# A change to a kernel

A Trainium2 kernel in raw Bass. Each change is traced through the code before it is run; then its result is given, and at the end why.

## The inputs

From the reference program:

~~~python
kernel_name = 'mk_seq_preln_d1_jaxref_r2_746ca2'
~~~

The reference program's inputs, by name, type and shape:

~~~text
L0_attn_x: float32 [8, 1024, 512]
L0_attn_w_qkv: float32 [512, 1536]
L0_attn_wo: float32 [512, 512]
L0_attn_lambda_q1: float32 [32]
L0_attn_lambda_q2: float32 [32]
L0_attn_lambda_k1: float32 [32]
L0_attn_lambda_k2: float32 [32]
L0_attn_norm_w: float32 [16, 32]
L0_ffn_fast_b: float32 [16, 16]
L0_ffn_w_fc: float32 [2048, 512]
L0_ffn_w_proj: float32 [512, 2048]
L0_ffn_u: float32 [2048, 16]
L0_ffn_v: float32 [16, 512]
L0_ffn_gate: float32 []
~~~

## The kernel

This version passes the check below. Parts that the changes do not touch are left out, as marked.

~~~python
import numpy as np
import concourse.bass as bass
from concourse import mybir
from contextlib import ExitStack
F32 = mybir.dt.float32
FR = mybir.dt.float32r
BF16 = mybir.dt.bfloat16
I32 = mybir.dt.int32
ALU = mybir.AluOpType
ACT = mybir.ActivationFunctionType
AX = mybir.AxisListType
B, S, E, H, HD = 8, 1024, 512, 16, 32
HID, RANK = 2048, 16
NP = H // 2
G = 16 * NP
SCALE = float(1.0 / np.sqrt(np.float32(HD)))
LAMBDA_INIT = 0.8
SAFE, TINY = 41.0, 2.0 ** -10
RING, NPB = 2, 4
NPAIR = B * NP
NSLOT = 16 * NPAIR
NC = 2 * B
NB2 = B * S // 512
TILES = (0, 4, 1, 5, 2, 6, 3, 7)
PIECES = {0: (0, 0, 6), 1: (0, 6, 12), 2: (1, 0, 8), 3: (1, 8, 12), 4: (2, 0, 6), 5: (2, 6, 12)}
TILE_BANK = (6, 7, 6)
ORDER = ((0, 1, 8, 2, 3, 9, 4, 5, 10, 6, 7, 11), (0, 1, 8, 2, 3, 4, 5, 6, 7, 9, 10, 11))
TERNARY = (0, 2, 3, 4)
STG = 8
ROWS = 50
def n_half(gg, c):
    return 2 * gg + c + 1
def pe_adds(P, j):
    return P >= NPAIR - NP
def n_add(P, j, t):
    left = 2 * (P - NPAIR + NP) + j
    return (2 * P + j) * 7 - max(left, 0) + max(t, 1)
def probabilities_read(e, s_add, s_sum, f):
    P, j, t = f // 16, (f // 8) % 2, f % 8
    if t == 7 and pe_adds(P, j):
        e.wait_ge(s_sum, 2 * P + j + 1)
    else:
        e.wait_ge(s_add, n_add(P, j, t))
def sum_bank(P, j):
    return 3 if 2 * P + j == 2 * NPAIR - 1 else 7
def tile_of(m):
    return 2 * m if m < 4 else 2 * (m - 4) + 1
def kind_of(T):
    C, i = divmod(T, 12)
    return C, ORDER[C % 2 if C >= 2 else 0][i]
def turned(P):
    return min(12 + P, 4 * NC)
def part_of(P):
    return (P // 4 + 3, P % 4) if P // 4 + 3 < NC else None
def build(nc, x, wqkv, wo, lq1, lq2, lk1, lk2, norm_w, fast_b, w_fc, w_proj, u, v, gate, out):
    x2d = nc.dram_tensor("x2_scratch", [B * S, E], F32, kind="Internal").ap()
    qsc = nc.dram_tensor("q_scratch", [2, 4, 8, 2, 16, S], F32, kind="Internal").ap()
    ksc = nc.dram_tensor("k_scratch", [2, 4, 8, 2, 16, S], F32, kind="Internal").ap()
    vsc = nc.dram_tensor("v_scratch", [2, NP, 128, 8, 64], F32, kind="Internal").ap()
    out_rows = out.rearrange("b s e -> (b s) e")
    with ExitStack() as top:
        ps = top.enter_context(nc.psum_tensor("ps", [128, 8, 512], F32))
        def sem(name):
            return top.enter_context(nc.semaphore(name))
        def sbuf(ctx, name, shape, dt=F32):
            return ctx.enter_context(nc.sbuf_tensor(name, shape, dt))
        ident = sbuf(top, "ident", [128, 128])
        small = sbuf(top, "small", [128, 64])
        ind = sbuf(top, "ind", [128, 8])
# ... lines 70 to 75 left out
        with ExitStack() as al:
            wf = sbuf(al, "wf", [128, 2, HID])
            ta = sbuf(al, "ta", [128, HID])
            tt = sbuf(al, "tt", [128, HID])
            tT = sbuf(al, "tT", [128, 4, HID], FR)
            tP = sbuf(al, "tP", [128, 16, E], FR)
# ... lines 82 to 125 left out
        kst = sbuf(g1, "kst", [128, RING, 2, S], FR)
# ... lines 127 to 132 left out
        on = sbuf(g1, "on", [128, E])
# ... lines 134 to 164 left out
        s_pool, s_cst, s_wh, s_wl, s_woh, s_wol, s_lame, s_lamv = (
            sem(n) for n in ("s_pool", "s_cst", "s_wh", "s_wl", "s_woh", "s_wol", "s_lame", "s_lamv"))
        s_lnv, s_lna = sem("s_lnv"), sem("s_lna")
        s_pst, s_pnv, s_pap, s_pta = (sem(n) for n in ("s_pst", "s_pnv", "s_pap", "s_pta"))
# ... lines 169 to 171 left out
        s_sc, s_exp, s_add, s_pv, s_gpe, s_gdve = (
            sem(n) for n in ("s_sc", "s_exp", "s_add", "s_pv", "s_gpe", "s_gdve"))
        s_sum, s_rln, s_rex, s_pt, s_ot, s_tr, s_raw, s_osq, s_ssq, s_rmln, s_rmex, s_on, s_oth, s_otl, s_owo, s_x2v = (
            sem(n) for n in ("s_sum", "s_rln", "s_rex", "s_pt", "s_ot", "s_tr", "s_raw", "s_osq", "s_ssq", "s_rmln",
                             "s_rmex", "s_on", "s_oth", "s_otl", "s_owo", "s_x2v"))
        s_scl, s_lru = sem("s_scl"), sem("s_lru")
        s_abs, s_tern, s_ttr, s_tt, s_w2p, s_w2a, s_w2v, s_vta, s_vtv, s_prow = (
            sem(n) for n in ("s_abs", "s_tern", "s_ttr", "s_tt", "s_w2p", "s_w2a", "s_w2v", "s_vta", "s_vtv", "s_prow"))
        s_yt, s_yh, s_yl, s_zp, s_za, s_zv, s_up, s_rb, s_sb, s_hh, s_hl, s_dn, s_dfin, s_fo, s_res = (
            sem(n) for n in ("s_yt", "s_yh", "s_yl", "s_zp", "s_za", "s_zv", "s_up", "s_rb", "s_sb", "s_hh", "s_hl",
                             "s_dn", "s_dfin", "s_fo", "s_res"))
        def stage(Q):
            return stp[:, (Q + 6) % STG] if Q < 16 else stg[:, Q % 2]
        def stored(e, Q):
            if Q < 16:
                e.wait_ge(s_stp[Q % STG], 32 * (Q // STG + 1))
            else:
                e.wait_ge(s_stg[Q % 2], 32 * (Q // 2 - 7))
# ... lines 190 to 194 left out
        def x_chunk(C):
            return x[C // 2, (C % 2) * 512:(C % 2) * 512 + 512, :].rearrange("(t p) e -> p t e", p=128)
        def wf_part(i, a):
            sc, col = (scf, 4 * i + a) if i < 4 else (scp, i - 4)
            return sc, col, slice(a * 512, a * 512 + 512)
        def gpsimd_program(e):
            e.memset(ident[:], 0.0).then_inc(s_pool, 1)
            e.memset(ind[:], 1.0).then_inc(s_pool, 1)
            e.memset(eps5, 1e-5).then_inc(s_pool, 1)
            e.memset(eps6, 1e-6).then_inc(s_pool, 1)
            e.wait_ge(s_pool, 4)
            e.affine_select(out=ident[:], in_=ident[:], compare_op=ALU.not_equal, fill=1.0, base=0,
                            pattern=[[-1, 128]], channel_multiplier=1).then_inc(s_pool, 1)
            e.affine_select(out=ind[:], in_=ind[:], compare_op=ALU.is_ge, fill=0.0, base=0, pattern=[[-16, 8]],
                            channel_multiplier=1).then_inc(s_pool, 1)
            e.wait_ge(s_pool, 6)
            e.affine_select(out=ind[:], in_=ind[:], compare_op=ALU.is_ge, fill=0.0, base=15, pattern=[[16, 8]],
                            channel_multiplier=-1).then_inc(s_pool, 1)
            for r in range(2):
                e.wait_ge(s_vsg[r], 16 * 2 * NC)
            e.memset(fba[:], 0.0).then_inc(s_pool, 1)
            e.memset(vrep[:], 0.0).then_inc(s_pool, 1)
            e.wait_ge(s_sum, 2 * NPAIR)
            e.memset(on1[:], 1.0).then_inc(s_pool, 1)
        def sync_x(e, C):
            if C:
                e.wait_ge(s_xt, 4 * C)
            e.dma_start(xin[:], x_chunk(C)).then_inc(s_x, 16)
        def sync_part(e, P):
            C, st = part_of(P)
            e.wait_ge(s_xt, turned(P) + 1)
            e.dma_start(xin[:, st, :], x_chunk(C + 1)[:, st, :]).then_inc(s_xp[st], 16)
        def sync_store_qk(e, b, c, i):
            m, Q = TILES[i], (2 * b + c) * 8 + i
            sc = (qsc if m < 4 else ksc)[b % 2, m % 4]
            e.wait_ge(s_qh, Q + 1)
            e.wait_ge(s_ql, Q + 1)
            if c == 0 and b >= 2:
                last = (b - 2) * NP + 2 * (m % 4)
                e.wait_ge(s_ring[last % 2], 128 * (last // 2 + 1))
                e.wait_ge(s_ring[(last + 1) % 2], 128 * ((last + 1) // 2 + 1))
            for part in range(2):
                e.dma_start(sc[:, part, :, c * 512:(c + 1) * 512], stage(Q)[:, part, :].bitcast(F32)) \
                    .then_inc(s_stp[Q % STG] if Q < 16 else s_stg[Q % 2], 16)
        def sync_store_v(e, b, c, st):
            t, V = 4 * c + st, (2 * b + c) * 4 + st
            e.wait_ge(s_v, V + 1)
            if b >= 2 and t in (0, 4):
                last = (b - 1) * NP - 1
                for r in range(RING):
                    e.wait_ge((s_vb if t else s_va)[r], 16 * ((last - 1 + (last - 1 + r) % 2) // 2 + 1))
            e.dma_start(vsc[b % 2, :, :, t, :].rearrange("q p d -> p q d"),
                        vsg[:, V % 2, :].rearrange("p (q d) -> p q d", q=NP)).then_inc(s_vsg[V % 2], 16)
        def sync_store(e, T):
            C, i = kind_of(T)
            if i < 8:
                sync_store_qk(e, C // 2, C % 2, i)
            else:
                sync_store_v(e, C // 2, C % 2, i - 8)
        def sync_load_qk(e, P):
            b, q = divmod(P, NP)
            r, tile, s0 = P % RING, q // 2, 4 * (q % 2)
            for m in (tile, tile + 4):
                stored(e, 2 * b * 8 + tile_of(m))
                stored(e, (2 * b + 1) * 8 + tile_of(m))
            if P >= RING:
                e.wait_ge(s_sc, n_half(16 * (P - RING) + 15, 1))
                e.wait_ge(s_shift[r], 64 * (P // RING))
            else:
                e.wait_ge(s_cst, 4)
            for dst, sc, both, again in ((qst, qsc, 0, 32), (kst, ksc, 16, 0)):
                for hh in range(2):
                    rows = sc[b % 2, tile, s0 + 2 * hh:s0 + 2 * hh + 2]
                    r0, r1 = 64 * hh + both, 64 * hh + again
                    e.dma_start(dst[r0:r0 + 32, r, :, :].bitcast(F32), rows.rearrange("j c d s -> (c d) j s")) \
                        .then_inc(s_ring[r], 16)
                    e.dma_start(dst[r1:r1 + 16, r, :, :].bitcast(F32), rows[:, 0].rearrange("j d s -> d j s")) \
                        .then_inc(s_ring[r], 16)
        def sync_load_v(e, P, half):
            b, q = divmod(P, NP)
            r, t0 = P % RING, 4 * half
            V = (2 * b + half) * 4 + 3
            e.wait_ge(s_vsg[1], 16 * (V // 2 + 1))
            e.wait_ge(s_vsg[0], 16 * ((V - 1) // 2 + 1))
            if P >= RING:
                e.wait_ge(s_pv, 16 * (P - RING) + 16)
            e.dma_start(vst[:, r, t0:t0 + 4, :], vsc[b % 2, q, :, t0:t0 + 4, :]).then_inc((s_vb if half else s_va)[r], 16)
        def sync_shift(e, P):
            r = P % RING
            e.wait_ge(s_gdve, 34 * (P + 1))
            e.wait_ge(s_flv, 6 * (P // NP + 1))
            if P >= RING:
                e.wait_ge(s_sc, n_half(16 * (P - RING) + 15, 1))
            for hh in range(2):
                for c in range(2):
                    row = 64 * hh + 48 + c
                    e.dma_start(qst[row:row + 1, r, :, :].bitcast(F32).rearrange("o j (st i) -> o (j st) i", i=128),
                                mh[16 * hh:16 * hh + 16, c, :].bitcast(F32)).then_inc(s_shift[r], 16)
        def sync_weights(e, i):
            if i >= 2:
                e.wait_ge(s_tern, 4 * (i - 1))
            else:
                e.wait_ge(s_tile, 24 * B)
            dst = wf[:, i % 2, :].rearrange("p (t e) -> p t e", t=4) if i < 4 else wf[:, i % 2, :]
            e.dma_start(dst, wsrc[i]).then_inc(s_wf[i % 2], 16)
        def sync_low_rank(e):
            for r in range(2):
                e.wait_ge(s_vsg[r], 16 * 2 * NC)
            e.dma_start(us[:], u.rearrange("(t p) r -> p t r", p=128)).then_inc(s_u, 16)
            e.wait_ge(s_pool, 9)
            for t8 in range(8):
                e.dma_start(fba[16 * t8:16 * t8 + 16, :].rearrange("p (q c) -> p q c", q=4)[:, :, 0:16], fb4) \
                    .then_inc(s_fb, 16)
            for q4 in range(4):
                e.dma_start(vrep[32 * q4:32 * q4 + 16, :], v).then_inc(s_fb, 16)
        def sync_post(e, X, d):
            if not 0 <= X < NPAIR:
                return
            b, p = divmod(X, NP)
            if d == 13:
                if X:
                    e.wait_ge(s_x2, 16 * X)
                e.dma_start(xr[:], x[b].rearrange("(d g) e -> g d e", g=32)[4 * p:4 * p + 4]).then_inc(s_xr, 16)
            if d == 16:
                e.wait_ge(s_x2v, X + 1)
                rows = x2d[b * S:(b + 1) * S, :].rearrange("(d g) e -> g d e", g=32)[4 * p:4 * p + 4]
                e.dma_start(rows, xr[:]).then_inc(s_x2, 16)
        def sync_posts(e, P, d):
            for a in range(3, 0, -1):
                sync_post(e, P - a, 8 * (a - 1) + d)
        def sync_rows(e, n):
            e.wait_ge(s_x2, 16 * NP * (n // 2 + 1))
            if n >= 2:
                e.wait_ge(s_res, 4 * (n - 1))
            else:
                e.wait_ge(s_pv, NSLOT - 3 + n)
                probabilities_read(e, s_add, s_sum, NSLOT - 4 + n)
            e.dma_start(x2[:, n % 2, :, :], x2d[n * 512:(n + 1) * 512, :].rearrange("(t p) e -> p t e", p=128)) \
                .then_inc(s_x2l[n % 2], 16)
        def sync_out(e, n, rt):
            e.wait_ge(s_res, 4 * n + rt + 1)
            rows = n * 512 + rt * 128
            e.dma_start(out_rows[rows:rows + 128, :], fo[:, rt, :]).then_inc(s_out[rt], 16)
        def sync_program(e):
# ... lines 339 to 349 left out
                sync_store(e, T)
                if T == 4:
                    e.dma_start(wos, wo.rearrange("(k p) n -> p k n", p=128)).then_inc(s_wo, 16)
                if T in (10, 21):
                    sync_x(e, 2 if T == 10 else 3)
                if T == 15:
                    sync_load_qk(e, 0)
                if T == 16:
                    sync_load_v(e, 0, 0)
            sync_shift(e, 0)
            sync_load_v(e, 0, 1)
            for P in range(NPAIR):
                w, more = P // 4, 3 * P + 24 < 24 * B
                for d in range(8):
                    if d == 0 and P + 1 < NPAIR:
                        sync_load_qk(e, P + 1)
                    if d == 6 and P + 1 < NPAIR:
                        sync_shift(e, P + 1)
                    if d in (2, 4, 6) and more:
                        sync_store(e, 3 * P + 24 + d // 2 - 1)
# ... lines 370 to 396 left out
            for rt in range(4):
                e.wait_ge(s_out[rt], 16 * NB2)
        def pe_turn(e, C, k, bk):
            e.wait_ge(s_lnv, 16 * (C + 1))
            for st in range(4):
                t = e.transpose(ps[:, bk, st * 128:(st + 1) * 128], xin[:, st, k * 128:(k + 1) * 128], ident[:])
            t.then_inc(s_xt, 1)
        def pe_part(e, P):
            C, st = part_of(P)
            e.wait_ge(s_pap, P + 1)
            e.wait_ge(s_pt, 2 * P + 1)
            for k in range(4):
                t = e.transpose(ps[:, 4, k * 128:(k + 1) * 128], xin[:, st, k * 128:(k + 1) * 128], ident[:])
            t.then_inc(s_xt, 1)
        def tile_read(e, T):
            C, i = kind_of(T)
            if i < 8:
                e.wait_ge(s_ql, 8 * C + i + 1)
            else:
                e.wait_ge(s_v, 4 * C + i - 7)
        def pe_tile(e, T, bk, n0, n1):
            C, i = kind_of(T)
            if n0 == 0 and T == 2:
# ... lines 420 to 439 left out
        def pe_flag(e, b, n):
            bk = 6 if b else 7
            if n == 0:
                e.wait_ge(s_flv, 6 * b + 2)
                if b:
                    tile_read(e, 24 + 3 * (b * NP - 1))
                else:
                    e.wait_ge(s_xtl, 12)
                e.matmul(ps[0:8, bk, 0:4], ind[:], nmx[:, 24:28], start=True, stop=True).then_inc(s_flp, 1)
            else:
                e.wait_ge(s_flv, 6 * b + 4)
                e.matmul(ps[0:1, bk, 8:9], nfl[0:8, 4:5], ones[0:8, 0:1], start=True, stop=True).then_inc(s_flp, 1)
        def load_flag(e, b):
            e.wait_ge(s_flv, 6 * b + 5)
            return e.value_load(fl[0:1, 0:1], min_val=0, max_val=8)
        def pe_shift(e, flag, P):
            r, base_pe, base_dve = P % RING, 33 * P, 34 * P
            with e.If(flag > 0):
# ... lines 458 to 471 left out
                e.wait_ge(s_gdve, base_dve + 32)
                e.transpose(ps[:, 0, 0:128], mx[:], ident[:]).then_inc(s_gpe, 1)
                e.wait_ge(s_gdve, base_dve + 34)
            with e.Else():
                e.sem_inc(s_gpe, 33)
        def pe_score(e, P, k, c):
# ... lines 478 to 481 left out
            if gg:
                e.wait_ge(s_exp, n_half(gg - 1, c))
            elif c == 0:
                e.wait_ge(s_ql, 16)
                e.wait_ge(s_v, 8)
            for hh in range(2):
                rows = slice(64 * hh, 64 * hh + ROWS)
                ins = e.matmul(ps[:, 2 * c + hh, :], kst[rows, r, j, t * 128:(t + 1) * 128],
                               qst[rows, r, j, c * 512:(c + 1) * 512], start=True, stop=True)
            ins.then_inc(s_sc, 1)
        def pe_pv(e, gg):
# ... lines 493 to 499 left out
            if t == 0:
# ... lines 501 to 504 left out
                if j == 0:
                    e.wait_ge(s_xtl, turned(P))
                elif P:
                    e.wait_ge(s_osq, P)
            for hh in range(2):
                for c in range(2):
                    c4 = 2 * hh + c
                    ins = e.matmul(ps[32 * c4:32 * c4 + 32, 4 + j, :], vst[:, r, t, 32 * hh:32 * hh + 32],
                                   pr[:, sl, c, hh, :], start=(t == 0), stop=(t == 7), skip_group_check=True)
            ins.then_inc(s_pv, 1)
        def pe_sum(e, X, j):
            e.wait_ge(s_add, n_add(X, j, 6 if pe_adds(X, j) else 7))
            bk = sum_bank(X, j)
            if bk == 3:
                e.wait_ge(s_exp, 2 * NSLOT)
            elif j == 0:
                e.wait_ge(s_rln, 2 * X)
                if 3 * X + 24 < 24 * B:
                    tile_read(e, 3 * X + 25)
            else:
                e.wait_ge(s_rln, 2 * X + 1)
                if X >= 2:
                    e.wait_ge(s_x2v, X - 1)
            for hh in range(2):
                for c in range(2):
                    c4 = 2 * hh + c
                    t = e.matmul(ps[32 * c4:32 * c4 + 32, bk, :], ones[:], acc[:, j, (2 * c + hh) * 512:(2 * c + hh + 1) * 512],
                                 start=True, stop=not pe_adds(X, j), skip_group_check=True)
            if pe_adds(X, j):
                gg = 16 * X + 8 * j + 7
                e.wait_ge(s_exp, n_half(gg, 1))
                for hh in range(2):
                    for c in range(2):
                        c4 = 2 * hh + c
                        t = e.matmul(ps[32 * c4:32 * c4 + 32, bk, :], ones[:], pr[:, gg % NPB, c, hh, :], start=False,
                                     stop=True, skip_group_check=True)
            t.then_inc(s_sum, 1)
        def pe_post(e, X, d):
            if not 0 <= X < NPAIR:
                return
            if d == 3:
                e.wait_ge(s_ot, X + 1)
                for kk in range(4):
                    t = e.transpose(ps[:, 5, kk * 128:(kk + 1) * 128], ot[:, kk * 128:(kk + 1) * 128], ident[:])
                t.then_inc(s_tr, 1)
            if d in (14, 15):
                if d == 14:
                    e.wait_ge(s_otl, X + 1)
                    e.wait_ge(s_rln, 2 * X + 5 if X < NPAIR - 2 else 2 * NPAIR - (X == NPAIR - 2))
                    e.wait_ge(s_wol, 1)
                    if X == NPAIR - 1:
# ... lines 556 to 564 left out
        def pe_posts(e, P, d):
            for a in range(3, 0, -1):
                pe_post(e, P - a, 8 * (a - 1) + d)
        def pe_up(e, n, i):
            bf, uu = n % 2, n * 16 + i
            bk = 4 + uu % 2
            if uu >= 2:
                e.wait_ge(s_rb, uu - 1)
# ... lines 573 to 584 left out
            if i == 0:
                e.wait_ge(s_za, 2 * (n + 1))
                e.wait_ge(s_zv, 2 * (n + 1))
            e.matmul(ps[:, bk, :], w2s[:, i * 128:(i + 1) * 128], zt[:, bf, :], start=False, stop=True) \
                .then_inc(s_up, 1)
        def pe_down(e, n, i):
            uu = n * 16 + i
            e.wait_ge(s_hl, uu + 1)
            if uu == 0:
                e.wait_ge(s_w2v, 6)
                e.wait_ge(s_vtv, 2)
                e.wait_ge(s_prow, 2)
                e.wait_ge(s_tt, 32)
            for rt in range(4):
                if i == 0 and n:
# ... lines 600 to 607 left out
        def pe_turn_rows(e, n, k):
            bk = 6 + k % 2
            e.wait_ge(s_lnv, 16 * (3 + n + 1))
            if k >= 2:
                e.wait_ge(s_yl, 4 * n + k - 1)
            elif n:
                e.wait_ge(s_zv, 2 * n)
                e.wait_ge(s_za, 2 * n)
                e.wait_ge(s_yl, 4 * n)
            else:
                e.wait_ge(s_tt, 32)
                e.wait_ge(s_rln, 2 * NPAIR)
            for st in range(4):
                t = e.transpose(ps[:, bk, st * 128:(st + 1) * 128], xn[:, st, k * 128:(k + 1) * 128], ident[:])
            t.then_inc(s_yt, 1)
        def pe_low_rank(e, n):
            e.wait_ge(s_yl, 4 * (n + 1))
            if n == 0:
                e.wait_ge(s_vtv, 2)
            i = 0
            for k in range(4):
                for y_ in (yh, yl):
                    t = e.matmul(ps[:, 6, :], vth[:, k, :], y_[:, n % 2, k, :], start=(i == 0), stop=(i == 7))
                    i += 1
            t.then_inc(s_zp, 1)
        def pe_ternary(e, i, m):
            u4 = 4 * i + m
            e.wait_ge(s_tern, u4 + 1)
            if u4:
                e.wait_ge(s_tt, u4)
            else:
                tile_read(e, 24 * B - 1)
            for k in range(4):
                t = e.transpose(ps[:, 6, k * 128:(k + 1) * 128], tt[:, (4 * m + k) * 128:(4 * m + k + 1) * 128], ident[:])
            t.then_inc(s_ttr, 1)
        def pe_low_rank_factors(e):
            e.wait_ge(s_exp, 2 * NSLOT)
            e.wait_ge(s_w2v, 1)
            for g in range(2):
                t = e.transpose(ps[:, 1, g * 128:(g + 1) * 128], us[:, 8 * g:8 * g + 8, :].rearrange("p t r -> p (t r)"),
                                ident[:])
            t.then_inc(s_w2p, 1)
            e.wait_ge(s_fb, 16 * 12)
            for k in range(4):
                t = e.transpose(ps[:, 0, k * 128:(k + 1) * 128], vrep[:, k * 128:(k + 1) * 128], ident[:])
            t.then_inc(s_w2p, 1)
        def pe_low_rank_weights(e, n):
            bk = 2 + n % 2
            e.wait_ge(s_w2v, 2 if n < 2 else n + 1)
            if n == 1:
                e.wait_ge(s_rln, 2 * NPAIR)
            for t4 in range(4):
                i = 4 * n + t4
                t = e.matmul(ps[:, bk, t4 * 128:(t4 + 1) * 128], fbm[:, i % 8, :], ut[:, i // 8, :], start=True,
                             stop=True)
            t.then_inc(s_w2p, 1)
        def pe_row_scales(e):
            e.wait_ge(s_pool, 10)
            e.wait_ge(s_prow, 1)
            e.wait_ge(s_w2v, 2)
            e.matmul(ps[:, 1, :], on1[:], dg[:].rearrange("p a n -> p (a n)"), start=True, stop=True) \
                .then_inc(s_w2p, 1)
        def tensor_program(e):
            e.wait_ge(s_pool, 7)
            for k in range(4):
                pe_turn(e, 0, k, k)
            for T in range(24):
# ... lines 675 to 690 left out
            for P in range(NPAIR):
                q = P % NP
                for d in range(8):
# ... lines 694 to 707 left out
                    if d in PIECES and 3 * P + 24 < 24 * B:
                        a, n0, n1 = PIECES[d]
                        T = 24 + 3 * P + a
                        if n0 == 0:
                            if a == 1:
                                e.wait_ge(s_rln, 2 * P)
                                e.wait_ge(s_flv, 5)
                                e.wait_ge(s_xtl, 12)
# ... lines 716 to 773 left out
        def act_ln(e, C, mv_, ln_, rs_):
            e.wait_ge(s_lnv, 16 * C + 8)
            e.activation(ln_[:, 0:4], mv_[:, :, 1], ACT.Ln, bias=eps5).then_inc(s_lna, 1)
            e.wait_ge(s_lna, 2 * C + 1)
            e.activation(rs_[:, 0:4], ln_[:, 0:4], ACT.Exp, scale=-0.5).then_inc(s_lna, 1)
        def act_turn(e, C, k, bk):
            e.wait_ge(s_xt, 4 * C + k + 1)
            if C >= 2 and k == 0:
                e.wait_ge(s_tile, 12 * (C - 1))
            e.activation(xth[:, C % 2, k, :], ps[:, bk, :], ACT.Copy).then_inc(s_xth, 1)
        def act_part_ln(e, w):
            e.wait_ge(s_pnv, 9 * w + 5)
            e.activation(ln_t[:, 0:4], mv[:, :, 1], ACT.Ln, bias=eps5).then_inc(s_pta, 1)
            e.wait_ge(s_pta, 2 * w + 1)
            e.activation(rs[:, 0:4], ln_t[:, 0:4], ACT.Exp, scale=-0.5).then_inc(s_pta, 1)
        def act_part_apply(e, P):
            st = P % 4
            e.wait_ge(s_pnv, 9 * (P // 4) + 9)
            e.activation(xin[:, st, :], xin[:, st, :], ACT.Identity, bias=ln_t[:, 20 + st:21 + st],
                         scale=rs[:, 8 + st:9 + st]).then_inc(s_pap, 1)
        def act_part(e, P):
            C, st = part_of(P)
            e.wait_ge(s_xt, turned(P) + 1)
            if st == 0:
                e.wait_ge(s_tile, 12 * (C - 1))
            e.activation(xth[:, C % 2, :, st * 128:(st + 1) * 128], ps[:, 4, :].rearrange("p (k n) -> p k n", k=4),
                         ACT.Copy).then_inc(s_xth, 1)
        def act_tile(e, T, bk):
            C, i = kind_of(T)
            e.wait_ge(s_tile, T + 1)
            if i < 8:
                Q = C * 8 + i
# ... lines 806 to 811 left out
                elif Q >= 18:
                    stored(e, Q - 2)
                    e.wait_ge(s_qx, Q - 1)
                e.activation(stage(Q)[:, 0, :], ps[:, bk, :], ACT.Copy).then_inc(s_qh, 1)
            else:
                V = 4 * C + i - 8
                if V >= 2:
                    e.wait_ge(s_vsg[V % 2], 16 * (V // 2))
                e.activation(vsg[:, V % 2, :], ps[:, bk, :], ACT.Copy, scale=TINY).then_inc(s_v, 1)
        def act_exp(e, P, k, c):
            gg = 16 * P + k
            sl = gg % NPB
            e.wait_ge(s_sc, n_half(gg, c))
            if c == 0:
# ... lines 826 to 829 left out
                else:
                    for slot in range(2 * gg, 2 * gg + 2):
                        Q = STG + (slot + 2) % STG
# ... lines 833 to 835 left out
        def act_sum_ln(e, X, j):
            e.wait_ge(s_sum, 2 * X + j + 1)
            if X:
                e.wait_ge(s_ot, X)
            e.activation(rl[:, j, :], ps[:, sum_bank(X, j), :], ACT.Ln, scale=TINY).then_inc(s_rln, 1)
        def act_sum_exp(e, X, j):
            e.wait_ge(s_rln, 2 * X + j + 1)
            e.activation(rl[:, j, :], rl[:, j, :], ACT.Exp, scale=-1.0).then_inc(s_rex, 1)
        def act_post(e, X, d, half):
# ... lines 845 to 872 left out
        def act_posts(e, P, d, half):
            for a in range(3, 0, -1):
                act_post(e, P - a, 8 * (a - 1) + d, half)
        def act_magnitudes(e, i, a):
            e.wait_ge(s_wf[i % 2], 16 * (i // 2 + 1))
            if i:
                e.wait_ge(s_tern, 4 * i)
            cs = wf_part(i, a)[2]
            total = scf[:, 3, 4 * i + a:4 * i + a + 1] if i < 4 else scq[:, i - 4, a:a + 1]
            e.activation(ta[:, cs], wf[:, i % 2, cs], ACT.Abs, accum_out=total).then_inc(s_abs, 1)
        def act_turn_rows(e, n, k):
            e.wait_ge(s_yt, 4 * n + k + 1)
            if n >= 2 and k == 0:
                e.wait_ge(s_up, 16 * (n - 1))
            e.activation(yh[:, n % 2, k, :], ps[:, 6 + k % 2, :], ACT.Copy).then_inc(s_yh, 1)
        def act_low_rank(e, n):
            e.wait_ge(s_zp, n + 1)
            if n >= 2:
                e.wait_ge(s_up, 16 * (n - 1))
            e.activation(zt[0:64, n % 2, :], ps[0:64, 6, :], ACT.Copy).then_inc(s_za, 1)
            if n:
                e.wait_ge(s_zv, 2 * n)
            e.activation(zq[64:96, :], ps[64:96, 6, :], ACT.Copy).then_inc(s_za, 1)
        def scalar_program(e):
            e.preload_act_table_set("natural_log_exp_and_others")
            e.wait_ge(s_pool, 4)
            act_ln(e, 0, mv, ln_t, rs)
            for k in range(4):
# ... lines 901 to 908 left out
                    e.wait_ge(s_lamv, 4)
                    e.activation(dt_[:, 2:4], dt_[:, 0:2], ACT.Exp).then_inc(s_lame, 1)
                if i == 4:
                    act_ln(e, C + 1, mv, ln_t, rs)
                if 6 <= i < 10:
                    act_turn(e, C + 1, i - 6, 4 + i - 6)
                if T == 18:
                    e.wait_ge(s_wo, 16)
                    e.activation(woh[:], wos, ACT.Copy).then_inc(s_woh, 1)
            for P in range(NPAIR):
                w, more = P // 4, 3 * P + 24 < 24 * B
                tile = P - (NPAIR - NP)
                for d in range(8):
                    k = 2 * d
                    act_exp(e, P, k, 0)
                    if d in (0, 3) and tile >= 0:
                        act_magnitudes(e, tile, 2 if d else 0)
                    if d == 5:
                        act_sum_ln(e, P, 0)
# ... lines 928 to 981 left out
        def wait_down(e, uu):
            n, i = divmod(uu, 16)
            if i == 15:
                e.wait_ge(s_dfin, 4 * n + 4)
            else:
                e.wait_ge(s_dn, 15 * n + i + 1)
        def dve_stats(e, C, i, xin_, st_):
            e.bn_stats(st_[:, i, :], xin_[:, i, :]).then_inc(s_lnv, 1)
        def dve_gather(e, C, st_, mv_):
            for i in range(4):
                e.wait_ge(s_lnv, 16 * C + i + 1)
                e.bn_aggr(mv_[:, i, :], st_[:, i, :]).then_inc(s_lnv, 1)
        def dve_newton(e, C, mv_, ln_, rs_):
            h, g = ln_[:, 8:12], ln_[:, 16:20]
            e.wait_ge(s_lna, 2 * C + 2)
            e.tensor_tensor(h, rs_[:, 0:4], rs_[:, 0:4], ALU.mult).then_inc(s_lnv, 1)
            e.wait_ge(s_lnv, 16 * C + 8)
            e.tensor_scalar(g, mv_[:, :, 1], 1e-5, -0.5, ALU.add, ALU.mult).then_inc(s_lnv, 1)
            e.wait_ge(s_lnv, 16 * C + 10)
            e.tensor_tensor(h, h, g, ALU.mult).then_inc(s_lnv, 1)
            e.wait_ge(s_lnv, 16 * C + 11)
            e.scalar_tensor_tensor(out=rs_[:, 8:12], in0=h, scalar=1.5, in1=rs_[:, 0:4], op0=ALU.add, op1=ALU.mult) \
                .then_inc(s_lnv, 1)
        def dve_apply(e, C, i, xin_, xout_, mv_, rs_):
            e.wait_ge(s_lnv, 16 * C + 12)
            e.tensor_scalar(xout_[:, i, :], xin_[:, i, :], mv_[:, i, 0:1], rs_[:, 8 + i:9 + i], ALU.subtract, ALU.mult) \
                .then_inc(s_lnv, 1)
        def dve_ln_step(e, C, n):
# ... lines 1010 to 1024 left out
            elif n > 6:
                if n == 7 and C > 3:
                    e.wait_ge(s_yt, 4 * (C - 3))
                dve_apply(e, C, n - 7, xi, xo, mv_, rs_)
        def dve_turn(e, C, k, bk):
            e.wait_ge(s_xth, 4 * C + k + 1)
            e.tensor_tensor(xtl[:, C % 2, k, :], ps[:, bk, :], xth[:, C % 2, k, :], ALU.subtract).then_inc(s_xtl, 1)
        def dve_part_stats(e, P):
            C, st = P // 4 + 3, P % 4
            for n in range(P - 1, P) if P else range(-4, 0):
                if n < 0:
                    e.wait_ge(s_x, 16 * 4)
                else:
                    e.wait_ge(s_xp[n % 4], 16 * (n // 4 + 1))
                e.bn_stats(st6[:, n % 4, :], xin[:, n % 4, :]).then_inc(s_pst, 1)
        def dve_part_gather(e, w):
            if w:
                e.wait_ge(s_pap, 4 * w)
            for i in range(4):
                e.wait_ge(s_pst, 4 * w + i + 1)
                e.bn_aggr(mv[:, i, :], st6[:, i, :]).then_inc(s_pnv, 1)
            e.wait_ge(s_pnv, 9 * w + 4)
            e.tensor_scalar(ln_t[:, 16:20], mv[:, :, 1], 1e-5, -0.5, ALU.add, ALU.mult).then_inc(s_pnv, 1)
        def dve_part_newton(e, w):
            h, g = ln_t[:, 8:12], ln_t[:, 16:20]
            e.wait_ge(s_pta, 2 * w + 2)
            e.tensor_tensor(h, rs[:, 0:4], rs[:, 0:4], ALU.mult).then_inc(s_pnv, 1)
            e.wait_ge(s_pnv, 9 * w + 6)
            e.tensor_tensor(h, h, g, ALU.mult).then_inc(s_pnv, 1)
            e.wait_ge(s_pnv, 9 * w + 7)
            e.scalar_tensor_tensor(out=rs[:, 8:12], in0=h, scalar=1.5, in1=rs[:, 0:4], op0=ALU.add, op1=ALU.mult) \
                .then_inc(s_pnv, 1)
            e.wait_ge(s_pnv, 9 * w + 8)
            e.scalar_tensor_tensor(out=ln_t[:, 20:24], in0=mv[:, :, 0], scalar=-1.0, in1=rs[:, 8:12], op0=ALU.mult,
                                   op1=ALU.mult).then_inc(s_pnv, 1)
        def dve_turn_part(e, P):
            C, st = part_of(P)
            e.wait_ge(s_xth, turned(P) + 1)
            cols = slice(st * 128, (st + 1) * 128)
            e.tensor_tensor(xtl[:, C % 2, :, cols], ps[:, 4, :].rearrange("p (k n) -> p k n", k=4), xth[:, C % 2, :, cols],
                            ALU.subtract).then_inc(s_xtl, 1)
        def dve_low(e, T, bk):
            C, i = kind_of(T)
            if i < 8:
                Q = C * 8 + i
                e.wait_ge(s_qh, Q + 1)
                e.tensor_tensor(stage(Q)[:, 1, :], ps[:, bk, :], stage(Q)[:, 0, :], ALU.subtract).then_inc(s_ql, 1)
        def dve_bound(e, T):
            C, i = kind_of(T)
            if i < 8:
                Q, col = C * 8 + i, (C % 2) * 8 + TILES[i]
                e.wait_ge(s_qh, Q + 1)
                if C >= 2 and i == 0:
                    e.wait_ge(s_flv, 6 * (C // 2 - 1) + 2)
                e.tensor_reduce(nmx[:, col:col + 1], stage(Q)[:, 0, :], AX.X, ALU.max, apply_absolute_value=True) \
                    .then_inc(s_qx, 1)
# ... lines 1081 to 1099 left out
        def dve_shift(e, flag, P):
# ... lines 1101 to 1114 left out
            with e.Else():
                e.sem_inc(s_gdve, 34)
        def dve_add(e, P, k):
            gg, j, t = 16 * P + k, k // 8, k % 8
            if t == 0 or (t == 7 and pe_adds(P, j)):
                return
            sl = gg % NPB
            e.wait_ge(s_exp, n_half(gg, 1))
            new = pr[:, sl].rearrange("p c h n -> p (c h n)")
            if t == 1:
                if P:
                    e.wait_ge(s_sum, 2 * (P - 1) + j + 1)
                else:
                    e.wait_ge(s_wol, 1)
                old = pr[:, (gg - 1) % NPB].rearrange("p c h n -> p (c h n)")
            else:
                e.wait_ge(s_add, n_add(P, j, t - 1))
                old = acc[:, j, :]
            e.tensor_tensor(acc[:, j, :], old, new, ALU.add).then_inc(s_add, 1)
        def dve_post(e, X, d, half):
            if not 0 <= X < NPAIR:
                return
            p = X % NP
            if d == 1 and half == 0:
                e.wait_ge(s_rex, 2 * X + 2)
                e.wait_ge(s_pv, 16 * X + 16)
                if X:
                    e.wait_ge(s_tr, X)
                e.scalar_tensor_tensor(out=ot[:], in0=ps[:, 5, :], scalar=neglam, in1=rl[:, 1, :], op0=ALU.mult,
                                       op1=ALU.mult).then_inc(s_pt, 1)
                e.wait_ge(s_pt, 2 * X + 2)
                e.tensor_tensor(ot[:], ot[:], rl[:, 0, :], ALU.add).then_inc(s_ot, 1)
            if d == 5 and half == 1:
                e.wait_ge(s_osq, X + 1)
                if X:
                    e.wait_ge(s_rmln, X)
                e.tensor_reduce(ms[:, 0, :], sq[:].rearrange("p (g d) -> p g d", d=HD), AX.X, ALU.add) \
                    .then_inc(s_ssq, 1)
            if d == 7 and half == 1:
                e.wait_ge(s_rmex, X + 1)
                heads = on[:].rearrange("p (g d) -> p g d", d=HD)
                e.tensor_tensor(heads, heads, ms[:, 2, :].unsqueeze(2).broadcast_to([128, 16, HD]), ALU.mult) \
                    .then_inc(s_on, 1)
            if d == 9 and half == 1:
                e.wait_ge(s_oth, X + 1)
                e.tensor_tensor(otl[:], on[:].rearrange("p (k n) -> p k n", k=4), oth[:], ALU.subtract) \
                    .then_inc(s_otl, 1)
            if d == 15 and half == 2:
                e.wait_ge(s_owo, X + 1)
                e.wait_ge(s_xr, 16 * (X + 1))
                e.scalar_tensor_tensor(out=xr[:], in0=ps[:, 7, :], scalar=nw[:, p:p + 1], in1=xr[:], op0=ALU.mult,
                                       op1=ALU.add).then_inc(s_x2v, 1)
        def dve_posts(e, P, d, half):
            for a in range(3, 0, -1):
                dve_post(e, P - a, 8 * (a - 1) + d, half)
        def dve_sum(e, X):
            e.wait_ge(s_rex, 2 * X + 1)
            e.wait_ge(s_pv, 16 * X + 8)
            e.tensor_tensor(rl[:, 0, :], ps[:, 4, :], rl[:, 0, :], ALU.mult).then_inc(s_pt, 1)
        def n_scale(i):
            return 7 * i + max(i - 4, 0)
        def dve_ternary_scale(e, i):
            fc, c = i < 4, n_scale(i)
# ... lines 1178 to 1193 left out
        def dve_ternary(e, i, a):
            sc, col, cs = wf_part(i, a)
            if i:
                e.wait_ge(s_ttr, 4 * i)
            e.wait_ge(s_scl, n_scale(i + 1) - 3 + a)
            e.scalar_tensor_tensor(out=tt[:, cs], in0=wf[:, i % 2, cs], scalar=sc[:, 1, col:col + 1], in1=ta[:, cs],
                                   op0=ALU.is_gt, op1=ALU.subtract).then_inc(s_tern, 1)
        def dve_turn_ternary(e, i, m):
            u4 = 4 * i + m
            e.wait_ge(s_ttr, u4 + 1)
            if u4 == 0:
                e.wait_ge(s_xtl, 4 * NC)
            if u4 == 16:
                stored(e, 8 * NC - 1)
                stored(e, 8 * NC - 2)
            dst = tT[:, :, u4 * 128:(u4 + 1) * 128] if i < 4 else tP[:, 4 * m:4 * m + 4, (i - 4) * 128:(i - 3) * 128]
            e.tensor_copy(dst, ps[:, 6, :].rearrange("p (k n) -> p k n", k=4)).then_inc(s_tt, 1)
        def dve_low_rank_u(e):
            e.wait_ge(s_scl, n_scale(4))
            e.reciprocal(scf[:, 1, :], scf[:, 0, :]).then_inc(s_lru, 1)
            e.wait_ge(s_lru, 1)
            e.wait_ge(s_small, 16 * 5)
            e.tensor_scalar(scf[:, 2, :], scf[:, 1, :], gatec, None, ALU.mult).then_inc(s_lru, 1)
            e.wait_ge(s_lru, 2)
            e.wait_ge(s_u, 16)
            for t in range(16):
                ins = e.tensor_scalar(us[:, t, :], us[:, t, :], scf[:, 2, t:t + 1], None, ALU.mult)
            ins.then_inc(s_w2v, 1)
        def dve_low_rank_weights(e, n):
            e.wait_ge(s_w2a, n + 1)
            rw, cols = slice(32, 64), slice(n * 512, (n + 1) * 512)
            e.tensor_tensor(w2s[rw, cols], ps[rw, 2 + n % 2, :], w2s[rw, cols], ALU.subtract).then_inc(s_w2v, 1)
        def vector_program(e):
            e.memset(ones[:], 1.0).then_inc(s_cst, 1)
            e.memset(mx[:], 0.0).then_inc(s_cst, 1)
            for n in range(5):
                dve_ln_step(e, 0, n)
# ... lines 1231 to 1234 left out
                e.tensor_tensor(wql[:, k, 0:2 * E], wst[:, k, 0:2 * E], wqh[:, k, 0:2 * E], ALU.subtract).then_inc(s_wl, 1)
                dve_turn(e, 0, k, k)
            for k in range(4):
                e.tensor_tensor(wql[:, k, 2 * E:3 * E], wst[:, k, 2 * E:3 * E], wqh[:, k, 2 * E:3 * E], ALU.subtract) \
                    .then_inc(s_wl, 1)
            for T in range(24):
                C, i = divmod(T, 12)
                dve_low(e, T, T % 4)
                dve_bound(e, T)
                if T == 0:
                    e.memset(kst[32:64, :, :, :].bitcast(F32), 1.0).then_inc(s_cst, 1)
                if T == 2:
                    e.memset(kst[96:128, :, :, :].bitcast(F32), 1.0).then_inc(s_cst, 1)
                    e.wait_ge(s_small, 16 * 5)
                    for a in range(2):
                        e.tensor_tensor(lam[:, 2 * a, :], lam[:, 2 * a, :], lam[:, 2 * a + 1, :], ALU.mult) \
                            .then_inc(s_lamv, 1)
                    e.wait_ge(s_lamv, 2)
                    for a in range(2):
                        e.tensor_reduce(dt_[:, a:a + 1], lam[:, 2 * a, :], AX.X, ALU.add).then_inc(s_lamv, 1)
                if T == 6:
                    e.wait_ge(s_lame, 1)
# ... lines 1257 to 1277 left out
            for P in range(NPAIR):
                w, q, more = P // 4, P % NP, 3 * P + 24 < 24 * B
                for d in range(8):
                    for half in range(2):
# ... lines 1282 to 1300 left out
                        if tile >= 0 and (d, half) == (4, 0):
                            dve_ternary_scale(e, tile)
                        if tile >= 0 and (d, half) in ((5, 1), (6, 0)):
                            for a in range(2):
                                dve_ternary(e, tile, 2 * (d - 5) + a)
                        if tile == 6 and (d, half) == (0, 0):
                            dve_low_rank_u(e)
                        if d == 7 and half == 1:
                            dve_post(e, P - 2, 15, 2)
                        dve_add(e, P, 2 * d + half)
                        if tile >= 1 and d in TERNARY and half == 1:
                            dve_turn_ternary(e, tile - 1, TERNARY.index(d))
                        if q == NP - 1 and P + 1 < NPAIR and (d, half) == (4, 0):
                            flag = load_flag(e, P // NP + 1)
                        if P + 1 < NPAIR and (d, half) == (5, 0):
                            dve_shift(e, flag, P + 1)
            for m in range(4):
                dve_turn_ternary(e, 7, m)
            dve_post(e, NPAIR - 2, 9, 1)
            e.wait_ge(s_fb, 16 * 12)
            e.wait_ge(s_pv, NSLOT)
            for t8 in range(8):
# ... lines 1323 to 1326 left out
            for n in range(4):
                ins = e.tensor_scalar(dg[:, n, :], ident[:], scp[:, 0, n:n + 1], None, ALU.mult)
            ins.then_inc(s_prow, 1)
            dve_post(e, NPAIR - 1, 1, 0)
# ... lines 1331 to 1383 left out
        def dve_turn_rows(e, n, k):
            e.wait_ge(s_yh, 4 * n + k + 1)
            e.tensor_tensor(yl[:, n % 2, k, :], ps[:, 6 + k % 2, :], yh[:, n % 2, k, :], ALU.subtract).then_inc(s_yl, 1)
        def dve_low_rank(e, n):
            e.wait_ge(s_za, 2 * (n + 1))
            e.tensor_tensor(zt[64:96, n % 2, :], ps[64:96, 6, :], zq[64:96, :], ALU.subtract).then_inc(s_zv, 1)
            e.tensor_copy(zt[96:128, n % 2, :], ps[96:128, 6, :]).then_inc(s_zv, 1)
        def dve_finish(e, n, rt):
            e.wait_ge(s_dfin, 4 * n + rt + 1)
            if n:
                e.wait_ge(s_out[rt], 16 * n)
            else:
                e.wait_ge(s_owo, NPAIR)
            e.tensor_tensor(fo[:, rt, :], ps[:, rt, :], prow[:], ALU.mult).then_inc(s_fo, 1)
        def dve_residual(e, n, rt):
            e.wait_ge(s_fo, 4 * n + rt + 1)
            e.tensor_tensor(fo[:, rt, :], fo[:, rt, :], x2[:, n % 2, rt, :], ALU.add).then_inc(s_res, 1)
# ... lines 1401 to 1406 left out
_INS = ['L0_attn_x', 'L0_attn_w_qkv', 'L0_attn_wo', 'L0_attn_lambda_q1', 'L0_attn_lambda_q2', 'L0_attn_lambda_k1',
        'L0_attn_lambda_k2', 'L0_attn_norm_w', 'L0_ffn_fast_b', 'L0_ffn_w_fc', 'L0_ffn_w_proj', 'L0_ffn_u', 'L0_ffn_v',
        'L0_ffn_gate']
_OUTS = [((B, S, E), 'float32')]
def kernel(**inputs):
# ... lines 1412 to 1417 left out
    for name in _INS:
        a = _np.ascontiguousarray(inputs[name])
        arrays[f"in_{name}_dram"] = a
        args.append(nc.dram_tensor(f"in_{name}_dram", a.shape, _mybir.dt.from_np(a.dtype), kind="ExternalInput").ap())
    for i, (shape, dtype) in enumerate(_OUTS):
        dt = _mybir.dt.from_np(_np.dtype(dtype))
        args.append(nc.dram_tensor(f"out_{i}_dram", shape, dt, kind="ExternalOutput").ap())
# ... lines 1425 to 1429 left out
~~~

## The check

Each version is built for the chip and then run in the instruction-level simulator with its race detector on. The run must end, and the outputs must be finite and agree with the reference within bounds. A version can fail by a data race, a semaphore race, a deadlock, NaN or inf, wrong values, a read of memory that it has not written, or a refusal by the build. The simulator fills memory that was never written with NaN and refuses most reads of bytes that still belong to an earlier tile. The race detector takes semaphore waits and drains, with what follows from them, as order. Queue order serves between TensorE's matmuls and transposes, except in the row-tile case below; on another engine it does not order a compute instruction's write after an earlier compute instruction's read, whatever the distance. It also counts as data races, when nothing orders them, two engines on one PSUM bank and 32-partition quadrant, reads included; two matmuls from different row tiles of one tiling mode into one bank and quadrant; and two Pool instructions in which different Q7 cores both read or both write the same 16 partitions, the cores being counted from each operand's start partition. A wait on an engine's compute instruction covers its earlier compute instructions. Most reads of SBUF or PSUM bytes last written under another tensor's name are refused, padding included.

## Change 1, to the kernel above

~~~diff
--- before.py
+++ after.py
@@ -41,6 +41,8 @@
         e.wait_ge(s_sum, 2 * P + j + 1)
     else:
         e.wait_ge(s_add, n_add(P, j, t))
+def ternary_bank(i, m):
+    return 7 if m == 2 and i < NP - 1 else 6
 def sum_bank(P, j):
     return 3 if 2 * P + j == 2 * NPAIR - 1 else 7
 def tile_of(m):
@@ -210,6 +212,9 @@
             e.wait_ge(s_pool, 6)
             e.affine_select(out=ind[:], in_=ind[:], compare_op=ALU.is_ge, fill=0.0, base=15, pattern=[[16, 8]],
                             channel_multiplier=-1).then_inc(s_pool, 1)
+            for hh in range(2):
+                e.wait_ge(s_pool, 7 + hh)
+                e.memset(kst[64 * hh + 32:64 * hh + 64, :, :, :].bitcast(F32), 1.0).then_inc(s_pool, 1)
             for r in range(2):
                 e.wait_ge(s_vsg[r], 16 * 2 * NC)
             e.memset(fba[:], 0.0).then_inc(s_pool, 1)
@@ -261,7 +266,7 @@
                 e.wait_ge(s_sc, n_half(16 * (P - RING) + 15, 1))
                 e.wait_ge(s_shift[r], 64 * (P // RING))
             else:
-                e.wait_ge(s_cst, 4)
+                e.wait_ge(s_pool, 9)
             for dst, sc, both, again in ((qst, qsc, 0, 32), (kst, ksc, 16, 0)):
                 for hh in range(2):
                     rows = sc[b % 2, tile, s0 + 2 * hh:s0 + 2 * hh + 2]
@@ -301,7 +306,7 @@
             for r in range(2):
                 e.wait_ge(s_vsg[r], 16 * 2 * NC)
             e.dma_start(us[:], u.rearrange("(t p) r -> p t r", p=128)).then_inc(s_u, 16)
-            e.wait_ge(s_pool, 9)
+            e.wait_ge(s_pool, 11)
             for t8 in range(8):
                 e.dma_start(fba[16 * t8:16 * t8 + 16, :].rearrange("p (q c) -> p q c", q=4)[:, :, 0:16], fb4) \
                     .then_inc(s_fb, 16)
@@ -356,7 +361,6 @@
                     sync_load_qk(e, 0)
                 if T == 16:
                     sync_load_v(e, 0, 0)
-            sync_shift(e, 0)
             sync_load_v(e, 0, 1)
             for P in range(NPAIR):
                 w, more = P // 4, 3 * P + 24 < 24 * B
@@ -521,6 +525,8 @@
                 e.wait_ge(s_rln, 2 * X)
                 if 3 * X + 24 < 24 * B:
                     tile_read(e, 3 * X + 25)
+                elif X > NPAIR - NP:
+                    e.wait_ge(s_tt, 4 * (X - (NPAIR - NP)) - 1)
             else:
                 e.wait_ge(s_rln, 2 * X + 1)
                 if X >= 2:
@@ -631,14 +637,16 @@
                     i += 1
             t.then_inc(s_zp, 1)
         def pe_ternary(e, i, m):
-            u4 = 4 * i + m
+            u4, bk = 4 * i + m, ternary_bank(i, m)
             e.wait_ge(s_tern, u4 + 1)
-            if u4:
-                e.wait_ge(s_tt, u4)
+            if bk == 7:
+                e.wait_ge(s_rln, 2 * (NPAIR - NP + i) + 2)
+            elif u4:
+                e.wait_ge(s_tt, u4 - 1 if m == 3 and i < 7 else u4)
             else:
                 tile_read(e, 24 * B - 1)
             for k in range(4):
-                t = e.transpose(ps[:, 6, k * 128:(k + 1) * 128], tt[:, (4 * m + k) * 128:(4 * m + k + 1) * 128], ident[:])
+                t = e.transpose(ps[:, bk, k * 128:(k + 1) * 128], tt[:, (4 * m + k) * 128:(4 * m + k + 1) * 128], ident[:])
             t.then_inc(s_ttr, 1)
         def pe_low_rank_factors(e):
             e.wait_ge(s_exp, 2 * NSLOT)
@@ -662,7 +670,7 @@
                              stop=True)
             t.then_inc(s_w2p, 1)
         def pe_row_scales(e):
-            e.wait_ge(s_pool, 10)
+            e.wait_ge(s_pool, 12)
             e.wait_ge(s_prow, 1)
             e.wait_ge(s_w2v, 2)
             e.matmul(ps[:, 1, :], on1[:], dg[:].rearrange("p a n -> p (a n)"), start=True, stop=True) \
@@ -915,6 +923,7 @@
                 if T == 18:
                     e.wait_ge(s_wo, 16)
                     e.activation(woh[:], wos, ACT.Copy).then_inc(s_woh, 1)
+            sync_shift(e, 0)
             for P in range(NPAIR):
                 w, more = P // 4, 3 * P + 24 < 24 * B
                 tile = P - (NPAIR - NP)
@@ -1207,7 +1216,7 @@
                 stored(e, 8 * NC - 1)
                 stored(e, 8 * NC - 2)
             dst = tT[:, :, u4 * 128:(u4 + 1) * 128] if i < 4 else tP[:, 4 * m:4 * m + 4, (i - 4) * 128:(i - 3) * 128]
-            e.tensor_copy(dst, ps[:, 6, :].rearrange("p (k n) -> p k n", k=4)).then_inc(s_tt, 1)
+            e.tensor_copy(dst, ps[:, ternary_bank(i, m), :].rearrange("p (k n) -> p k n", k=4)).then_inc(s_tt, 1)
         def dve_low_rank_u(e):
             e.wait_ge(s_scl, n_scale(4))
             e.reciprocal(scf[:, 1, :], scf[:, 0, :]).then_inc(s_lru, 1)
@@ -1241,10 +1250,7 @@
                 C, i = divmod(T, 12)
                 dve_low(e, T, T % 4)
                 dve_bound(e, T)
-                if T == 0:
-                    e.memset(kst[32:64, :, :, :].bitcast(F32), 1.0).then_inc(s_cst, 1)
                 if T == 2:
-                    e.memset(kst[96:128, :, :, :].bitcast(F32), 1.0).then_inc(s_cst, 1)
                     e.wait_ge(s_small, 16 * 5)
                     for a in range(2):
                         e.tensor_tensor(lam[:, 2 * a, :], lam[:, 2 * a, :], lam[:, 2 * a + 1, :], ALU.mult) \
@@ -1307,9 +1313,9 @@
                             dve_low_rank_u(e)
                         if d == 7 and half == 1:
                             dve_post(e, P - 2, 15, 2)
-                        dve_add(e, P, 2 * d + half)
                         if tile >= 1 and d in TERNARY and half == 1:
                             dve_turn_ternary(e, tile - 1, TERNARY.index(d))
+                        dve_add(e, P, 2 * d + half)
                         if q == NP - 1 and P + 1 < NPAIR and (d, half) == (4, 0):
                             flag = load_flag(e, P // NP + 1)
                         if P + 1 < NPAIR and (d, half) == (5, 0):
~~~

### Trace

1. The hunks in order.
   - `ternary_bank` is added: bank 7 for m == 2 and i < 7, else bank 6.
   - `gpsimd_program` gains two `kst` memsets, partitions 32:64 and 96:128, on `s_pool`.
   - `sync_load_qk` waits `s_pool` 9 instead of `s_cst` 4.
   - `sync_low_rank` waits `s_pool` 11 instead of 9.
   - `sync_shift(e, 0)` leaves the sync program.
   - `pe_sum` gains an `s_tt` wait for j == 0 and X > 56.
   - `pe_ternary` takes its bank and waits from the new function.
   - `pe_row_scales` waits `s_pool` 12 instead of 10.
   - `sync_shift(e, 0)` enters the scalar program before its P loop.
   - `dve_turn_ternary` reads the chosen bank.
   - The two Vector `kst` memsets go.
   - `dve_add` moves behind `dve_turn_ternary`.

2. `s_pool` counts. Four memsets give 4, two selects 6, the third select 7. `e.wait_ge(s_pool, 7 + hh)` passes at 7, the first memset makes 8, and the second waits for 8 and makes 9. Then `fba` gives 10, `vrep` 11 and `on1` 12. The waits 9, 11 and 12 name exactly the `kst`, `vrep` and `on1` completions.

3. Do the Pool memsets collide by core? Counted from start partition 32, cores 0 and 1 write 32:64, where cores 2 and 3 wrote `ident` and `ind`; the wait for 7 orders that. The second waits for 8. `fba` follows with no direct wait for 9. Between them stands `e.wait_ge(s_vsg[r], 16 * 2 * NC)`, needing all 64 V stores. Sync issues the later ones after `sync_load_qk(e, 0)` at T == 15, which waited `s_pool` 9. So `fba` is behind both. SBUF is a legal memory for Pool.

4. Who reads `kst` rows 48:50? `pe_score` takes `ROWS` = 50. The loads write rows 0:48 of each half; rows 48 and 49 stay 1.0 from the memset, under the name `kst`. Loads for P = 0 and P = 1 both wait `s_pool` 9 first, so the overlap at rows 32:48 is ordered, and PE's ring wait inherits the order if it stands in the unprinted head of `pe_score`. Two ring slots lie in the one memset.

5. What did `s_cst` 4 also carry? It covered the `ones` and `mx` memsets. `ones` is read in `pe_sum` after `s_add`, and in `pe_flag` after `s_flv`, both from later Vector instructions. `mx` is transposed after `s_gdve`. `s_cst` now stops at 2; no printed line waits for more. Whether `kst` shares bytes with an early buffer lies in unprinted allocations, and no printed line shows it.

6. `sync_shift(0)` on scalar. It waits `s_gdve` 34 and `s_flv` 6, then issues four DMAs, adding 64 to `s_shift[0]`. The Trainium skill on DMA gives plain copies to SP or ACT. Could ACT block itself? The flag needs the T loop's tiles and `s_xtl` 12, both fed by ACT before this point. `act_exp` for P = 0 waits `s_sc`, behind the shift anyway. The else branches add 33 and 34, so `s_gdve` arrives either way.

7. Is `s_shift[0]` raced by two issuers? The next adder is `sync_shift(2)` on sync. It follows `sync_load_qk(2)`, which waits `s_shift[0]` ≥ 64, the full count of the scalar DMAs. Ordered. Without the shift, sync goes to `sync_load_v(0, 1)` and `sync_load_qk(1)`: `vst` slot 0 and ring slot 1. These keep their own waits on `s_vsg` and the stores; they touch neither `mh` nor `qst` slot 0.

8. Bank 7 at a middle trip, P = 60, i = 3, m = 2. PE waits `s_rln` ≥ 2·59 + 2 = 120: ACT has read sum(59, 1). That sum had itself waited `s_x2v` ≥ 58, so Vector has read post 57. The bank is free of earlier readers. Vector copies at d = 3, half 1, raising `s_tt` to 15. `pe_sum(60, 0)` waits 4·4 − 1 = 15. Post 58 waits `s_rln` 121, which is sum(60, 0) read. The tenants are therefore chained.

9. First and last. For i = 0, P = 57: PE waits 114, and `pe_sum(57, 0)` waits `s_tt` 3, the copy of m = 2. For i = 6, P = 63: PE waits 126, and the sum waits 27 = 4·6 + 3. For i = 7 every m stays in bank 6 with wait u4. Tile 190, in bank 7, was read before sum(55, 0). X = 56 has no ternary before it, and `X > NPAIR - NP` skips it.

10. Bank 6. m = 3 waits u4 − 1 = 4i + 2, the copies of m = 0 and 1; the last bank-6 tenant is m = 1. m = 1 waits 4i + 1; the next m = 0 waits 4i + 4. Reader and writer pick the same `ternary_bank(i, m)`.

11. Could the `s_rln` wait hang PE? In the old code m = 2 waited for the copy of m = 1, at Vector d = 2. Vector d = 1 runs `dve_post(P - 1, 1, 0)`, which waits `s_rex` 2P, after both logs of P − 1. So on PE `pe_sum(P - 1, 1)` already preceded m = 2, or the passing version would have stalled. The new wait needs nothing later.

12. Could the `s_tt` wait in `pe_sum(P, 0)` hang? It needs PE's m = 2 ahead of this sum. Vector reaches d = 3 half 1 with add k = 6 done, and its earlier adds wait only sums of P − 1. The place in `tensor_program` is left out; ACT takes this sum's log at d = 5, Vector takes m = 2 at d = 3, which fits that order without proving it.

13. `dve_add` behind the turn. At d = 2, m = 1 now precedes add k = 5. PE would have to need add 5 before m = 1: exponent 9 reuses slot 5 of `NPB` = 4, far beyond d = 2. At d = 0, add 1 gates exponents 4 and 5, two steps ahead. At d = 3, k = 7 returns at once for these pairs. At d = 4, add 9 gates exponent 12. The order of adds themselves, hence `n_add`, is unchanged.

14. Weighing: no printed line yields a fault. The riskiest new access is the m = 2 transpose into bank 7; `s_rln` before it and the `s_tt` wait in `pe_sum` close both sides. What remains is unprinted: PE's position of m = 2, and early sharing of `kst` bytes. The forecast is a pass.

Verdict before the run: it passes the check (chance of passing: 80 in 100).

### Result

The version passed the check. It also gave the right result on a Trainium2 chip.

## Why change 1 passed

A near version failed with a data race:

~~~text
RaceCondition: Serialization hazard (Pool instruction with Q7 core 2 writing SBUF partitions 32-47 then Pool instruction with Q7 core 0 writing SBUF partitions 32-47): the earlier instruction is Pool instruction #12 and engine Pool is only synchronized with Pool instructions through #11 when the current instruction issues; two Q7 cores both reading, or both writing, the same 16 SBUF partitions at the same time can corrupt data and hang the Pool engine (seen on trn2 hardware). Make the Pool engine wait for the earlier instruction's completion before it issues the current one.
Earlier instruction:
[cut]
~~~

From that version to this one:

~~~diff
--- before.py
+++ after.py
@@ -214,5 +214,6 @@
                             channel_multiplier=-1).then_inc(s_pool, 1)
             for hh in range(2):
-                e.memset(kst[64 * hh + 32:64 * hh + 64, :, :, :].bitcast(F32), 1.0).then_inc(s_cst, 1)
+                e.wait_ge(s_pool, 7 + hh)
+                e.memset(kst[64 * hh + 32:64 * hh + 64, :, :, :].bitcast(F32), 1.0).then_inc(s_pool, 1)
             for r in range(2):
                 e.wait_ge(s_vsg[r], 16 * 2 * NC)
@@ -266,5 +267,5 @@
                 e.wait_ge(s_shift[r], 64 * (P // RING))
             else:
-                e.wait_ge(s_cst, 4)
+                e.wait_ge(s_pool, 9)
             for dst, sc, both, again in ((qst, qsc, 0, 32), (kst, ksc, 16, 0)):
                 for hh in range(2):
@@ -306,5 +307,5 @@
                 e.wait_ge(s_vsg[r], 16 * 2 * NC)
             e.dma_start(us[:], u.rearrange("(t p) r -> p t r", p=128)).then_inc(s_u, 16)
-            e.wait_ge(s_pool, 9)
+            e.wait_ge(s_pool, 11)
             for t8 in range(8):
                 e.dma_start(fba[16 * t8:16 * t8 + 16, :].rearrange("p (q c) -> p q c", q=4)[:, :, 0:16], fb4) \
@@ -670,5 +671,5 @@
             t.then_inc(s_w2p, 1)
         def pe_row_scales(e):
-            e.wait_ge(s_pool, 10)
+            e.wait_ge(s_pool, 12)
             e.wait_ge(s_prow, 1)
             e.wait_ge(s_w2v, 2)
~~~

The easiest break is on the Pool engine. The third `affine_select` on `ind[:]` starts at partition 0, so core 2 writes partitions 32-47. The added memset of `kst[64 * hh + 32:64 * hh + 64, ...]` starts, for hh = 0, at partition 32, so core 0 writes 32-47. The deciding rule comes from the check's text and the message: cores are counted from the operand's start, and Pool must wait for the earlier instruction's completion. The skill page on GPSIMD adds that consecutive Pool instructions are no barrier between cores.

The near version kept the memsets on `s_cst` with no wait after that select. Its message names core 2, then core 0, on 32-47, with Pool synchronized only through #11. The earlier instruction #12 is likely that select, since the last wait before it, `s_pool` 6, covers only the instructions before it. `e.wait_ge(s_pool, 7 + hh)` supplies 7 at hh = 0, which is the select's own increment.

The later `fba` memset, again counted from partition 0, is held by `s_vsg`. Sync issues the later V stores only after `sync_load_qk(e, 0)` waited `s_pool` 9.

Before the change the `kst` memsets ran on Vector, so no such Pool pair existed.

The bank-7 transposes are held by `s_rln` before them and the `s_tt` wait in `pe_sum`. A version without those was not run.

The trace in hindsight. The forecast was right. Step 3 decided it: it counted cores 0 and 1 against cores 2 and 3 on partitions 32:64 and named the wait for 7, the exact hazard of the near version.

Step 13 is false in "exponent 9 reuses slot 5 of NPB = 4". The index is `gg % NPB`, so entries 5 and 9 both use slot 1; its conclusion stands.

The recounts in steps 8 to 10 hold: 120, 58, 15 and 121 at P = 60; 114 and 3 first; 126 and 27 last.

Steps 4, 6, 11 and 12 lean on left-out lines: the head of `pe_score`, the post calls and the sum's place in `tensor_program`. The pass settles, for the checker, the doubts about early sharing of `kst` bytes and about PE's place for m = 2.

To carry over. When a memset moves to Pool and its operand starts at a partition other than 0, count the Q7 cores from that start, compare them with the neighbouring Pool instructions on the same 16 partitions, and look for a wait or an explicit drain on Pool from which the earlier one's completion follows.
